# Spacing the layer-3 gathers on the GpSimd queue with small scratch memsets

A Trainium2 kernel in raw Bass, reviewed for correctness before it was run.

## The reference

~~~python
import numpy as np
import jax
import jax.numpy as jnp
def _softmax(x, axis=-1):
    return jax.nn.softmax(x, axis=axis)
def _gelu(x):
    return jax.nn.gelu(x, approximate=True)
def _silu(x):
    return jax.nn.silu(x)
def _sigmoid(x):
    return jax.nn.sigmoid(x)
def _layernorm(x, axis=-1, eps=1e-5):
    m = jnp.mean(x, axis=axis, keepdims=True)
    v = jnp.var(x, axis=axis, keepdims=True)
    return (x - m) / jnp.sqrt(v + eps)
def _scatter_add(tgt, idx, src, axis=0):
    return tgt.at[idx].add(src)
def _segment_sum(src, seg, n):
    return jax.ops.segment_sum(src, seg, n)
kernel_name = 'mk_adj_resnorm_d4_adj_128_c7d676'
def setup_inputs(seed: int = 0):
    np.random.seed(seed)
    _w = jnp.asarray
    def _rec_inputs():
        import jax
        import jax.numpy as jnp
        _gk = jax.random.key(seed)
        x = -0.000929 + 1 * jax.random.normal(jax.random.fold_in(_gk, 1), (2708, 128), jnp.float32)
        _a = jax.random.bernoulli(jax.random.fold_in(_gk, 2), 0.0014771, (2708, 2708))
        _a = jnp.logical_or(_a, jnp.swapaxes(_a, -1, -2))
        _a = jnp.logical_or(_a, jnp.eye(2708, dtype=bool))
        _af = _a.astype(jnp.float32)
        _af = _af * jax.random.uniform(jax.random.fold_in(_gk, 3), (2708, 2708), jnp.float32, 0.05, 1)
        adj = _af
        return x, adj
    x, adj = _rec_inputs()
    def _L0_gnn_setup():
        import jax, jax.numpy as jnp
        import numpy as np
        N = 8192
        F_IN = 128
        F_OUT = 128
        ALPHA = 0.2
        NEG_INF = -9000000000000000.0
        def _signed_adj(key, n, p=0.002):
            r = jax.random.uniform(key, (n, n), dtype=jnp.float32)
            return jnp.where(r < p, 1.0, jnp.where(r > 1.0 - p, -1.0, 0.0)).astype(jnp.float32)
        key = jax.random.key(seed)
        k_h, k_na, k_ea, k_w, k_a = jax.random.split(key, 5)
        h = jax.random.normal(k_h, (N, F_IN), dtype=jnp.float32)
        node_adj = _signed_adj(k_na, N)
        edge_adj = _signed_adj(k_ea, N)
        lim_w = 1.414 * np.sqrt(6.0 / (F_IN + F_OUT))
        W = jax.random.uniform(k_w, (F_IN, F_OUT), dtype=jnp.float32, minval=-lim_w, maxval=lim_w)
        lim_a = 1.414 * np.sqrt(6.0 / (2 * F_OUT + 1))
        a = jax.random.uniform(k_a, (2 * F_OUT, 1), dtype=jnp.float32, minval=-lim_a, maxval=lim_a)
        return {'h': h, 'node_adj': node_adj, 'edge_adj': edge_adj, 'W': W, 'a': a}
    _L0_gnn_all = _L0_gnn_setup()
    _L0_gnn_in = {k: v for k, v in _L0_gnn_all.items() if k in ('W', 'a', )}
    del _L0_gnn_all
    def _L1_gnn_setup():
        import jax, jax.numpy as jnp
        import numpy as np
        N = 8192
        IN_DIM = 128
        OUT_DIM = 128
        EDGE_P = 0.002
        key = jax.random.key(seed)
        k1, k2, k3, k4 = jax.random.split(key, 4)
        H = jax.random.normal(k1, (N, IN_DIM), dtype=jnp.float32)
        A = (jax.random.uniform(k2, (N, N)) < EDGE_P).astype(jnp.float32)
        limit = np.sqrt(6.0 / (IN_DIM + OUT_DIM)).astype(np.float32)
        W = jax.random.uniform(k3, (OUT_DIM, IN_DIM), minval=-limit, maxval=limit, dtype=jnp.float32)
        bound = 1.0 / np.sqrt(IN_DIM)
        b = jax.random.uniform(k4, (OUT_DIM,), minval=-bound, maxval=bound, dtype=jnp.float32)
        return {'H': H, 'A': A, 'W': W, 'b': b}
    _L1_gnn_all = _L1_gnn_setup()
    _L1_gnn_in = {k: v for k, v in _L1_gnn_all.items() if k in ('W', 'b', )}
    del _L1_gnn_all
    def _L2_gnn_setup():
        import jax, jax.numpy as jnp
        import numpy as np
        N, IN_DIM, OUT_DIM, HEADS = (4096, 128, 32, 4)
        EDGE_PROB = 0.015
        key = jax.random.key(seed)
        k1, k2, k3, k4 = jax.random.split(key, 4)
        x = jax.random.normal(k1, (N, IN_DIM), dtype=jnp.float32)
        adj = (jax.random.uniform(k2, (N, N)) < EDGE_PROB).astype(jnp.float32)
        adj = jnp.maximum(adj, jnp.eye(N, dtype=jnp.float32))
        W = jax.random.normal(k3, (IN_DIM, OUT_DIM * HEADS), dtype=jnp.float32) / np.sqrt(IN_DIM).astype(np.float32)
        a = jax.random.normal(k4, (2 * OUT_DIM,), dtype=jnp.float32) / np.sqrt(2 * OUT_DIM).astype(np.float32)
        return {'x': x, 'adj': adj, 'W': W, 'a': a}
    _L2_gnn_all = _L2_gnn_setup()
    _L2_gnn_in = {k: v for k, v in _L2_gnn_all.items() if k in ('W', 'a', )}
    del _L2_gnn_all
    def _L3_gnn_setup():
        import jax, jax.numpy as jnp
        import numpy as np
        LN_EPS = 1e-05
        key = jax.random.key(seed)
        ks = jax.random.split(key, 6)
        N, D = (1024, 128)
        return {'node_feats': jax.random.normal(ks[0], (N, D), dtype=jnp.float32), 'adj': jax.random.uniform(ks[1], (N, N), dtype=jnp.float32), 'msg_w': jax.random.normal(ks[2], (D, 2 * D), dtype=jnp.float32) * 0.05, 'msg_b': jax.random.normal(ks[3], (D,), dtype=jnp.float32) * 0.05, 'upd_w': jax.random.normal(ks[4], (D, 2 * D), dtype=jnp.float32) * 0.05, 'upd_b': jax.random.normal(ks[5], (D,), dtype=jnp.float32) * 0.05, 'ln_w': jnp.ones((D,), dtype=jnp.float32), 'ln_b': jnp.zeros((D,), dtype=jnp.float32)}
    _L3_gnn_all = _L3_gnn_setup()
    _L3_gnn_in = {k: v for k, v in _L3_gnn_all.items() if k in ('msg_w', 'msg_b', 'upd_w', 'upd_b', 'ln_w', 'ln_b', )}
    del _L3_gnn_all
    return {
        "x": x,
        "adj": adj,
        "L0_gnn_W": _L0_gnn_in["W"],
        "L0_gnn_a": _L0_gnn_in["a"],
        "L1_gnn_W": _L1_gnn_in["W"],
        "L1_gnn_b": _L1_gnn_in["b"],
        "L2_gnn_W": _L2_gnn_in["W"],
        "L2_gnn_a": _L2_gnn_in["a"],
        "L3_gnn_msg_w": _L3_gnn_in["msg_w"],
        "L3_gnn_msg_b": _L3_gnn_in["msg_b"],
        "L3_gnn_upd_w": _L3_gnn_in["upd_w"],
        "L3_gnn_upd_b": _L3_gnn_in["upd_b"],
        "L3_gnn_ln_w": _L3_gnn_in["ln_w"],
        "L3_gnn_ln_b": _L3_gnn_in["ln_b"],
    }
def reference(x, adj, L0_gnn_W, L0_gnn_a, L1_gnn_W, L1_gnn_b, L2_gnn_W, L2_gnn_a, L3_gnn_msg_w, L3_gnn_msg_b, L3_gnn_upd_w, L3_gnn_upd_b, L3_gnn_ln_w, L3_gnn_ln_b):
    import jax
    import jax.numpy as jnp
    def _L0_gnn_ref(h, node_adj, edge_adj, W, a):
        import jax, jax.numpy as jnp
        import numpy as np
        N = 8192
        F_IN = 128
        F_OUT = 128
        ALPHA = 0.2
        NEG_INF = -9000000000000000.0
        def _signed_adj(key, n, p=0.002):
            r = jax.random.uniform(key, (n, n), dtype=jnp.float32)
            return jnp.where(r < p, 1.0, jnp.where(r > 1.0 - p, -1.0, 0.0)).astype(jnp.float32)
        hw = h @ W
        pos = (node_adj > 0).astype(hw.dtype)
        neg = (node_adj < 0).astype(hw.dtype)
        h_plus = pos @ hw
        h_minus = neg @ hw
        a1, a2 = (a[:F_OUT], a[F_OUT:])
        e_plus = jax.nn.leaky_relu((h_plus @ a1 + h_minus @ a2)[:, 0], ALPHA)
        e_minus = jax.nn.leaky_relu((h_minus @ a1 + h_plus @ a2)[:, 0], ALPHA)
        scores = jnp.where(edge_adj > 0, e_plus[None, :], NEG_INF)
        scores = jnp.where(edge_adj < 0, e_minus[None, :], scores)
        attn = jax.nn.softmax(scores, axis=1)
        h_prime = attn * edge_adj @ hw
        return h_prime
    def _L1_gnn_ref(H, A, W, b):
        import jax, jax.numpy as jnp
        import numpy as np
        N = 8192
        IN_DIM = 128
        OUT_DIM = 128
        EDGE_P = 0.002
        n = A.shape[0]
        A_t = A + jnp.eye(n, dtype=A.dtype)
        D = A_t.sum(axis=1)
        D_inv = jnp.where(D > 0, D ** (-0.5), jnp.zeros_like(D))
        A_norm = D_inv[:, None] * A_t * D_inv[None, :]
        HW = H @ W.T + b
        return jax.nn.relu(A_norm @ HW)
    def _L2_gnn_ref(x, adj, W, a):
        import jax, jax.numpy as jnp
        import numpy as np
        N, IN_DIM, OUT_DIM, HEADS = (4096, 128, 32, 4)
        EDGE_PROB = 0.015
        n = x.shape[0]
        xp = (x @ W).reshape(n, HEADS, OUT_DIM)
        a_j, a_i = (a[:OUT_DIM], a[OUT_DIM:])
        s_j = jnp.einsum('nhd,d->nh', xp, a_j)
        s_i = jnp.einsum('nhd,d->nh', xp, a_i)
        scale = jnp.float32(1.0 / np.sqrt(OUT_DIM))
        e = (s_i[:, None, :] + s_j[None, :, :]) * scale
        e = e + ((1.0 - adj) * jnp.float32(-1000000000.0))[:, :, None]
        att = jax.nn.softmax(e, axis=1)
        out = jnp.einsum('ijh,jhd->ihd', att, xp)
        return out.reshape(n, HEADS * OUT_DIM)
    def _L3_gnn_ref(node_feats, adj, msg_w, msg_b, upd_w, upd_b, ln_w, ln_b):
        import jax, jax.numpy as jnp
        import numpy as np
        LN_EPS = 1e-05
        D = node_feats.shape[-1]
        s = node_feats @ msg_w[:, :D].T
        d = node_feats @ msg_w[:, D:].T
        messages = jax.nn.gelu(s[:, None, :] + d[None, :, :] + msg_b, approximate=False)
        aggregated = jnp.einsum('ijd,ij->id', messages, adj)
        combined = jnp.concatenate([node_feats, aggregated], axis=-1)
        new_feats = combined @ upd_w.T + upd_b
        h = jax.nn.gelu(new_feats, approximate=False) + node_feats
        mu = jnp.mean(h, axis=-1, keepdims=True)
        var = jnp.var(h, axis=-1, keepdims=True)
        return (h - mu) / jnp.sqrt(var + LN_EPS) * ln_w + ln_b
    x = _layernorm(x + _L0_gnn_ref(x, adj, adj, L0_gnn_W, L0_gnn_a), axis=-1)
    x = _layernorm(x + _L1_gnn_ref(x, adj, L1_gnn_W, L1_gnn_b), axis=-1)
    x = _layernorm(x + _L2_gnn_ref(x, adj, L2_gnn_W, L2_gnn_a), axis=-1)
    x = _layernorm(x + _L3_gnn_ref(x, adj, L3_gnn_msg_w, L3_gnn_msg_b, L3_gnn_upd_w, L3_gnn_upd_b, L3_gnn_ln_w, L3_gnn_ln_b), axis=-1)
    return x
_drawn_inputs = setup_inputs
def setup_inputs(seed=0):
    import zlib
    import numpy as np
    out = dict(_drawn_inputs(seed))
    spreads = {'L3_gnn_ln_w': (1.0, 0.2), 'L3_gnn_ln_b': (0.0, 0.1)}
    factors = {'L3_gnn_upd_b': 3.414}
    for name, (base, spread) in spreads.items():
        noise = np.random.default_rng([zlib.crc32(name.encode()), seed]).standard_normal(out[name].shape)
        drawn = base * np.exp(spread * noise) if base else spread * noise
        out[name] = jnp.asarray(drawn.astype(out[name].dtype))
    for name, factor in factors.items():
        out[name] = (out[name] * factor).astype(out[name].dtype)
    return out
~~~

## The kernel before

This version passed the check below.

Parts that the change does not touch are left out, as marked.

~~~python
from contextlib import ExitStack
import concourse.bass as bass
from concourse import mybir
F32 = mybir.dt.float32
BF16 = mybir.dt.bfloat16
I32 = mybir.dt.int32
U32 = mybir.dt.uint32
ALU = mybir.AluOpType
ACT = mybir.ActivationFunctionType
AX = mybir.AxisListType
P = 128
D = 128
HEADS, HD = 4, 32
SLOPE = 0.2
EPS = 1e-5
NEG_INF = 9.0e15
BANK = 512
NB = 22
SEGS = 6
SEG = 452
W2 = D + HEADS
RING = 9
ROWS = 2
EARLY = 4
FIRST = 5
AHEAD = 15
LATE = 14
TAIL = 7
TAIL1 = 5
TOP = 7
CAP = 4
EDGE = 3 * SEGS * 8 + 1
LISTED = EDGE + 128
EW = LISTED + 128
GROUPS2 = [(0, 4), (4, 4), (8, 4), (12, 4), (16, 3), (19, 2), (21, 1)]
QUEUE3 = 6
MSLOTS = 10
SUMS = 7 - CAP
LEAD3 = 3
SLOT_BANK = 2
PAIRS = 11
PAIR, SECOND = 246, 120
OWN = (SECOND, PAIR - SECOND)
KM, KO = 14, 24
O1, O2, O3 = 2 * D + 1, D + HEADS, 3 * D
W3 = D
def wait_apart(eng, always, waits):
    waits = [(s, v if isinstance(v, int) else eng.to_reg(v)) for s, v in waits if not (isinstance(v, int) and v == 0)]
    eng.wait_ge(always, 1)
    for s, v in waits:
        eng.wait_ge(s, v)
class Steps:
    def __init__(self, eng, sem, per_call=0, always=None):
        self.eng, self.sem, self.per_call, self.always = eng, sem, per_call, always
        self.base, self.count = 0, 0
    def call(self, n):
        assert self.count in (0, self.per_call), self.count
        self.base, self.count = n * self.per_call, 0
    def done(self, instruction, apart=False):
        instruction.then_inc(self.sem, 1)
        self.count += 1
        if apart:
            wait_apart(self.eng, self.always, [(self.sem, self.base + self.count)])
        else:
            self.eng.wait_ge(self.sem, self.base + self.count)
def build(nc, x, xT, adj, adjT, w0, w0T, a0, w1T, b1, w2, w2T, a2, wsT, wdT, msg_b, u1T, u2T, upd_b, ln_w, ln_b, out):
    N = x.shape[0]
    LAST = N - P * (NB - 1)
    assert N == PAIR * (PAIRS - 1) + SECOND + P and 0 < LAST < P and SEGS * SEG >= N > (SEGS - 1) * SEG
    def dram(name, shape):
        return nc.dram_tensor(name, shape, F32).ap()
    near0 = dram("near0", (N, D))
    own1 = dram("own1", (N, O1))
    near2, near2f = dram("near2", (N, W2)), dram("near2f", (N, D))
    own2 = dram("own2", (N, O2))
    near3 = dram("near3", (N, W3))
    own3 = dram("own3", (N, O3))
    epem = [dram(f"e{c}", (N, 1)) for c in range(2)]
    sj = [dram(f"sj{c}", (N, 1)) for c in range(HEADS)]
    ctx = ExitStack()
    with ctx:
        def sb(name, shape, dt=F32, life=ctx):
            return life.enter_context(nc.sbuf_tensor(name, shape, dt))
        def sem(name):
            return ctx.enter_context(nc.semaphore(name))
        def flat(buffer, at, n, w):
            return buffer[:, :, :].rearrange("p a b -> p (a b)")[:, at:at + n * w].rearrange("p (n w) -> p n w", w=w)
        def rn(n):
            return P if n < NB - 1 else LAST
        chunks = [(c, min(BANK, N - c)) for c in range(0, N, BANK)]
        CH = len(chunks)
        def blocks_of(c):
            return list(range(4 * c, min(4 * c + 4, NB)))
        def mm(pe, dst, lhsT, rhs, start, stop):
            return pe.matmul(dst, lhsT, rhs, start=start, stop=stop, skip_group_check=True)
        ident, ones = sb("ident", [P, P]), sb("ones", [P, P])
        others, before = sb("others", [P, P]), sb("before", [P, P])
        owned = sb("owned", [P, NB])
        iota = sb("iota", [P, CAP * P])
        places = sb("places", [P, SEGS * 8])
        offs = sb("offs", [P, SEGS * 8])
        ecol = sb("ecol", [P, CAP])
        selz = sb("selz", [P, 4])
        eps = sb("eps", [P, 1])
        w0T_s, w0a, w1T_s = sb("w0T_s", [P, D]), sb("w0a", [P, D + 1]), sb("w1T_s", [P, D])
        w2c = sb("w2c", [P, D + 2 * HEADS])
        a0_s, a2_s = sb("a0_s", [P, 1]), sb("a2_s", [P, 2 * HEADS])
        w3c, u2T_s = sb("w3c", [P, 3 * D]), sb("u2T_s", [P, D])
        b1_b, b3_b = sb("b1_b", [P, D]), sb("b3_b", [P, 2 * D])
        lnw_b, lnb_b = sb("lnw_b", [P, D]), sb("lnb_b", [P, D])
        wa_sum, thr = sb("wa_sum", [P, 1]), sb("thr", [P, 1])
        flag = sb("flag", [P, 1], I32)
        X = sb("X", [P, NB, D])
        hwu = sb("hwu", [P, NB, W2])
        edges = sb("edges", [P, NB, 2 * SEGS * 8])
        lrow = sb("lrow", [P, NB])
        T8, diag = sb("T8", [P, NB, 8]), sb("diag", [P, NB])
        IX = sb("IX", [P, NB, TOP], I32)
        posf = sb("posf", [P, NB, TOP])
        uf = sb("uf", [P, 2, NB])
        u3 = sb("u3", [P, NB, 4], BF16)
        w3 = sb("w3", [P, NB, 32], BF16)
        zd = sb("zd", [P, NB, 2])
        ee = sb("ee", [P, 2, NB])
        emx, gm = sb("emx", [P, 2]), sb("gm", [2, 3])
        gsum = sb("gsum", [P, 2])
        nmx0 = sb("nmx0", [P, 1])
        wts = sb("wts", [P, 3, NB])
        dinv = sb("dinv", [P, 2, NB])
        rz0 = sb("rz0", [P, 2, NB])
        st6 = sb("st6", [P, 4, 6])
        mv = sb("mv", [P, NB, 2])
        std = sb("std", [P, NB])
        rstd = sb("rstd", [P, NB])
        nmr = sb("nmr", [P, NB])
        cnt = sb("cnt", [P, NB])
        negs = sb("negs", [P, NB])
        rowid = sb("rowid", [P, NB])
        wf = sb("wf", [P, 3, NB])
        WIX = sb("WIX", [P, NB], I32)
        rank = sb("rank", [P, 6, NB])
        bad, badv = sb("bad", [P, 8]), sb("badv", [P, 4, NB])
        bads = sb("bads", [P, 1])
        life = ExitStack()
        ring = sb("ring", [P, RING, N], life=life)
        binT = sb("binT", [P, 2, N], BF16, life=life)
        rows = sb("rows", [P, ROWS, N], life=life)
        xT_s = sb("xT_s", [P, NB * D], life=life)
        accT = sb("accT", [P, 2, BANK], life=life)
        tt = sb("tt", [P, 2, 4, D], life=life)
        xcT = sb("xcT", [P, 2, BANK], life=life)
        V64 = sb("V64", [P, 2, SEGS * 8], life=life)
        I64 = sb("I64", [P, 2, SEGS * 8], U32, life=life)
        pos8 = sb("pos8", [P, 2, 8], U32, life=life)
        j64 = sb("j64", [P, SEGS * 8], life=life)
        look = sb("look", [P, TOP, SEGS * 8], life=life)
        found = sb("found", [P, TOP], life=life)
        life.close()
        hw1 = xT_s[:, :].rearrange("p (n d) -> p n d", d=D)
        w2T_s = accT[:, 0, 0:D]
        zsb = xcT
        life = ExitStack()
        pd3 = sb("pd3", [P, NB, D], life=life)
        x3T = sb("x3T", [P, NB, P], life=life)
        layer2_life = ExitStack()
        G2 = sb("G2", [P, NB, D], life=layer2_life)
        sum2 = sb("sum2", [P, 2, 4, D], life=layer2_life)
        layer2_life.close()
        Go = sb("Go", [P, 2, CAP, D], life=life)
        agg = sb("agg", [P, 2, D], life=life)
        msgo, aggS = sb("msgo", [P, 2, CAP, D], life=life), sb("aggS", [P, 2, 2 * P], life=life)
        hh, xb = sb("hh", [P, 2, D], life=life), sb("xb", [P, 2, D], life=life)
        t3, yo = sb("t3", [P, 2, D], life=life), sb("yo", [P, 2, 2, D], life=life)
        A = sb("A", [P, CAP, 2 * P], life=life)
        sb("to_ring_4", [P, 4 * N - 2 * NB * D - 40 * D], life=life)
        E2 = sb("E2", [P, NB, EW], life=life)
        G3 = sb("G3", [P, QUEUE3, TOP + 1, D], life=life)
        sb("to_rows", [P, (RING + 1) * N - 4 * N - NB * EW - QUEUE3 * (TOP + 1) * D], life=life)
        ranks_life = ExitStack()
        more = sb("more", [P, 2, NB, SEGS * 8], life=ranks_life)
        ranks_life.close()
        M = sb("M", [P, MSLOTS, CAP * P], life=life)
        Mh = sb("Mh", [P, 2, CAP * P], life=life)
        listed = sb("listed", [P, CAP, EDGE], life=life)
        ownL = sb("ownL", [P, 2, CAP, D], life=life)
        entry, erow = sb("entry", [P, 11, CAP, 2], life=life), sb("erow", [P, 11, CAP], life=life)
        IO = sb("IO", [P, 11, CAP], I32, life=life)
        life.close()
        life = ExitStack()
        g_xT = sb("g_xT", [P, N], life=life)
        u1_b = sb("u1_b", [P, N], life=life)
        junk = sb("junk", [P, N], life=life)
        grows = sb("grows", [P, 4, N], life=life)
        cols = sb("cols", [P, 2, N], life=life)
        G = sb("G", [P, KO, W2], life=life)
        prodg = sb("prodg", [P, KO, D], life=life)
        zero = sb("zero", [1, P + BANK], life=life)
        a0g = sb("a0g", [P, 2], life=life)
        wag, wa1 = sb("wag", [P, 2, P], life=life), sb("wa1", [P, 2], life=life)
        xo = sb("xo", [P, D], life=life)
        Z, rz, gnmx = sb("Z", [P, HEADS], life=life), sb("rz", [P, HEADS], life=life), sb("gnmx", [P, HEADS], life=life)
        zz, ez, ge = sb("zz", [P, 4], life=life), sb("ez", [P, 2], life=life), sb("ge", [P, 2], life=life)
        dpos, dsum = sb("dpos", [P, 1], life=life), sb("dsum", [P, 1], life=life)
        t, t2 = sb("t", [P, D], life=life), sb("t2", [P, D], life=life)
        gst6, gmv, gstd, grstd = (sb("gst6", [P, 6], life=life), sb("gmv", [P, 2], life=life), sb("gstd", [P, 2], life=life),
                                  sb("grstd", [P, 1], life=life))
        xTb, hwm, o1 = sb("xTb", [P, P], life=life), sb("hwm", [P, D], life=life), sb("o1", [P, O1], life=life)
        in2, in3 = sb("in2", [P, O2], life=life), sb("in3", [P, O3], life=life)
        n3t, o3, yt = sb("n3t", [P, W3], life=life), sb("o3", [P, O3], life=life), sb("yt", [P, D], life=life)
        st6g, mvg = sb("st6g", [P, PAIRS, 6], life=life), sb("mvg", [P, NB, 2], life=life)
        stdg, rstdg = sb("stdg", [P, NB], life=life), sb("rstdg", [P, NB], life=life)
        tg, x2T = sb("tg", [P, PAIRS, D], life=life), sb("x2T", [P, PAIRS, D], life=life)
        life.close()
        GP = PAIRS
        own1_all = flat(grows, 0, NB, O1)
        n2t = flat(grows, NB * O1, NB, W2)
        o2t = flat(cols, 0, NB, O2)
        ps = ctx.enter_context(nc.psum_tensor("ps", [P, 8 * BANK], F32))
        def bank(b, at=0, width=BANK):
            return ps[:, b * BANK + at:b * BANK + at + width]
        acc = ps[:, 6 * BANK:6 * BANK + D]
        trn = ps[:, 6 * BANK + D:6 * BANK + 2 * D]
        prj = ps[:, 7 * BANK:8 * BANK]
        slot_weights = bank(SLOT_BANK, 0, NB * 8).rearrange("p (n k) -> p n k", k=8)
        list_bank = ps[:, (8 - CAP) * BANK:8 * BANK].rearrange("p (k e) -> p k e", e=BANK)
        threes = [(q, min(3, GP - q)) for q in range(0, GP, 3)]
        def yps(g):
            return ps[:, 3 * g * BANK:3 * g * BANK + GP * D].rearrange("p (q d) -> p q d", d=D)
        def p2ps(c, m):
            at, w = (6 + c % 2) * BANK, D + 2 * HEADS
            return ps[:, at:at + m * w].rearrange("p (q w) -> p q w", w=w)
        s_const = sem("s_const")
        s_near = sem("s_near")
        s_w, s_x, s_w2, s_diag, s_xl = sem("s_w"), sem("s_x"), sem("s_w2"), sem("s_diag"), sem("s_xl")
        s_ring = [sem(f"s_ring{b}") for b in range(RING)]
        s_rows = [sem(f"s_rows{b}") for b in range(ROWS)]
        s_later = [sem(f"s_later{b}") for b in range(ROWS)]
        s_n2, s_n3, s_out = sem("s_n2"), sem("s_n3"), [sem("s_out_a"), sem("s_out_b")]
        s_g = [sem(f"s_g{b}") for b in range(8)]
        s_go = [sem("s_go_a"), sem("s_go_b")]
        k_set = sem("k_set")
        (p_wa, p_hw, p_e, p_ecol, p_gm, p_w2a) = (sem("p_wa"), sem("p_hw"), sem("p_e"), sem("p_ecol"),
                                                              sem("p_gm"), sem("p_w2a"))
        p_l0, p_z, p_sum, p_hw1, p_l1 = sem("p_l0"), sem("p_z"), sem("p_sum"), sem("p_hw1"), sem("p_l1")
# ... lines 245 to 357 left out
        TURNS = -(-N // KO)
        GTAIL = N - KO * (TURNS - 1)
# ... lines 360 to 688 left out
        SLOTS = CH + 4
# ... lines 690 to 692 left out
            return min(NB, p + 1 + max(0, p - (MAIN0 - (TAIL + 1))))
        NG3 = NB // 2
        def pair3(g):
            return (2 * g, 2 * g + 1) if g < NG3 - 1 else (2 * g + 1, 2 * g)
        def turn3(n):
            return 2 * (n // 2) + pair3(n // 2).index(n)
        def first_slot(n):
            return 0 if n < NB - 1 else TOP
        past2 = [16 * count for first, count in GROUPS2] + [0]
        @block.sync
        def _(sp):
            sp.dma_start(w0T_s[:, :], w0T).then_inc(s_w, 16)
            sp.dma_start(a0_s[:, :], a0[0:D, :]).then_inc(s_w, 16)
            sp.dma_start(w0a[:, 0:D], w0).then_inc(s_w, 16)
            sp.dma_start(xT_s[:, 0:N], xT).then_inc(s_x, 16)
            def load_ring(j):
                sp.dma_start(ring[0:rn(j), j % RING, :], adjT[j * P:j * P + rn(j), :]).then_inc(s_ring[j % RING], 16)
            def load_rows(n):
                if n >= ROWS:
                    sp.wait_ge(v_row, n - ROWS + 1)
                sp.dma_start(rows[0:rn(n), n % ROWS, :], adj[n * P:n * P + rn(n), :]).then_inc(s_rows[n % ROWS], 16)
            for j in range(NB):
                if j >= RING:
                    sp.wait_ge(c_sg, j - RING + 1)
                load_ring(j)
                if j in (1, 4, 9, 13):
                    load_rows((1, 4, 9, 13).index(j))
                if j == NB - 8:
                    sp.wait_ge(c_hw, 8)
                    sp.dma_start(bass.AP(near0.tensor, 0, [[D, P], [P * D, NB - 1], [1, D]]), hwu[:, 0:NB - 1, 0:D]).then_inc(s_near, 16)
                    sp.dma_start(near0[P * (NB - 1):N, :], hwu[0:LAST, NB - 1, 0:D]).then_inc(s_near, 16)
            sp.dma_start(X[:, 0:NB - 1, :], bass.AP(x.tensor, 0, [[D, P], [P * D, NB - 1], [1, D]])).then_inc(s_xl, 16)
            sp.dma_start(X[0:LAST, NB - 1, :], x[P * (NB - 1):N, :]).then_inc(s_xl, 16)
            for p in range(NB - RING):
                sp.wait_ge(p_l0, p + 1)
                sp.wait_ge(c_sg, NB + p + 1)
                load_ring(NB - RING - 1 - p)
            for j in range(RING, NB):
                sp.wait_ge(p_l1, j - RING + 1)
                sp.wait_ge(c_neg, j - RING + 1)
                load_ring(j)
            for c in range(CH):
                blocks = blocks_of(c)
                sp.wait_ge(c_pr, c + 1)
                full = [n for n in blocks if n < NB - 1]
                sp.dma_start(bass.AP(near2f.tensor, blocks[0] * P * D, [[D, P], [P * D, len(full)], [1, D]]),
                             hwu[:, blocks[0]:blocks[0] + len(full), 0:D]).then_inc(s_n2, 16)
                if NB - 1 in blocks:
                    sp.dma_start(near2f[P * (NB - 1):N, :], hwu[0:LAST, NB - 1, 0:D]).then_inc(s_n2, 16)
            for g, (first, count) in enumerate(GROUPS2):
                sp.wait_ge(c_d, g + 1)
                if first < NB - 1:
                    sp.dma_start(bass.AP(near3.tensor, first * P * D, [[D, P], [P * D, count], [1, D]]),
                                 pd3[:, first:first + count, 0:D]).then_inc(s_n3, 16)
                else:
                    sp.dma_start(near3[P * (NB - 1):N, :], pd3[0:LAST, NB - 1, 0:D]).then_inc(s_n3, 16)
            for g in range(NG3):
                sp.wait_ge(v_out, g + 1)
                for i in range(2):
                    n = 2 * g + i
                    sp.dma_start(out[n * P:n * P + rn(n), :], yo[0:rn(n), g % 2, i, :]).then_inc(s_out[g % 2], 16)
            sp.wait_ge(s_out[0], 32 * (NG3 - NG3 // 2))
            sp.wait_ge(s_out[1], 32 * (NG3 // 2))
            general_if_needed(sp, general_sp)
        @block.gpsimd
        def _(pool):
            pool.memset(ident[:, :], 0.0).then_inc(k_set, 1)
            pool.memset(others[:, :], 1.0).then_inc(k_set, 1)
            pool.memset(before[:, :], 1.0).then_inc(k_set, 1)
            pool.memset(owned[:, :], 1.0).then_inc(k_set, 1)
            pool.iota(iota[:, :], pattern=[[1, CAP * P]], base=0, channel_multiplier=0,
                      allow_small_or_imprecise_dtypes=True).then_inc(k_set, 1)
            pool.iota(places[:, :], pattern=[[1, SEGS * 8]], base=0, channel_multiplier=0,
                      allow_small_or_imprecise_dtypes=True).then_inc(k_set, 1)
            pool.iota(offs[:, :], pattern=[[SEG, SEGS], [0, 8]], base=0, channel_multiplier=0,
                      allow_small_or_imprecise_dtypes=True).then_inc(k_set, 1)
            pool.iota(ecol[:, :], pattern=[[P, CAP]], base=1, channel_multiplier=1,
                      allow_small_or_imprecise_dtypes=True).then_inc(k_set, 1)
            pool.iota(rowid[:, :], pattern=[[P, NB]], base=0, channel_multiplier=1,
                      allow_small_or_imprecise_dtypes=True).then_inc(k_set, 1)
            pool.wait_ge(v_set, 1)
            pool.iota(lrow[:, 0:NB:2], pattern=[[0, NG3]], base=0, channel_multiplier=1,
                      allow_small_or_imprecise_dtypes=True).then_inc(k_set, 1)
            pool.iota(lrow[:, 1:NB:2], pattern=[[0, NG3]], base=P, channel_multiplier=1,
                      allow_small_or_imprecise_dtypes=True).then_inc(k_set, 1)
            pool.wait_ge(k_set, 11)
            pool.affine_select(out=others[:, :], in_=others[:, :], compare_op=ALU.not_equal, fill=0.0, base=0,
                               pattern=[[-1, P]], channel_multiplier=1).then_inc(k_set, 1)
            pool.affine_select(out=ident[:, :], in_=ident[:, :], compare_op=ALU.not_equal, fill=1.0, base=0,
                               pattern=[[-1, P]], channel_multiplier=1).then_inc(k_set, 1)
            pool.affine_select(out=before[:, :], in_=before[:, :], compare_op=ALU.is_gt, fill=0.0, base=0,
                               pattern=[[1, P]], channel_multiplier=-1).then_inc(k_set, 1)
            for h, blocks in ((0, owned[:, 0:NB:2]), (1, owned[:, 1:NB - 1:2])):
                pool.affine_select(out=blocks, in_=blocks, compare_op=ALU.is_gt, fill=0.0, base=OWN[h],
                                   pattern=[[0, PAIRS - h]], channel_multiplier=-1).then_inc(k_set, 1)
            def all_begun(so_far):
                if so_far:
                    pool.wait_ge(o_g, so_far)
            def gather(dst, table, index, signal):
                pool.indirect_dma_start(out=dst, out_offset=None, in_=table,
                                        in_offset=bass.IndirectOffsetOnAxis(ap=index, axis=0), engine_sem=o_g).then_inc(signal, 16)
            for dst, src in [(w2c[:, 0:D], w2), (w2T_s, w2T), (w1T_s[:, :], w1T), (w3c[:, 0:D], wdT),
                             (w3c[:, D:2 * D], wsT), (w3c[:, 2 * D:3 * D], u1T), (u2T_s[:, :], u2T),
                             (b1_b[:, :], b1.partition_broadcast(P)), (b3_b[:, 0:D], msg_b.partition_broadcast(P)),
                             (b3_b[:, D:2 * D], upd_b.partition_broadcast(P)),
                             (lnw_b[:, :], ln_w.partition_broadcast(P)), (lnb_b[:, :], ln_b.partition_broadcast(P))]:
                pool.dma_start(dst, src).then_inc(s_w2, 16)
            for c in range(2):
                for g in range(HEADS):
                    pool.dma_start(a2_s[HD * g:HD * g + HD, HEADS * c + g:HEADS * c + g + 1],
                                   a2[HD * c:HD * c + HD].rearrange("(d a) -> d a", a=1)).then_inc(s_w2, 16)
            pool.memset(found[:, :], 0.0)
            for n in range(NB):
                r = rn(n)
                if n + ROWS < EARLY:
                    pool.wait_ge(v_pos, n + 1)
                elif n + ROWS < NB:
                    pool.wait_ge(v_row, n + 1)
                    pool.dma_start(rows[0:rn(n + ROWS), n % ROWS, :],
                                   adj[(n + ROWS) * P:(n + ROWS) * P + rn(n + ROWS), :]).then_inc(s_later[n % ROWS], 16)
                    pool.wait_ge(v_pos, n + 1)
                else:
                    pool.wait_ge(v_pos, n + 1)
                lk = Steps(pool, o_look)
                lk.base = n * 9
                lk.done(pool.tensor_tensor(look[0:r, :, :], places[0:r, :].unsqueeze(1).broadcast_to([r, TOP, SEGS * 8]),
                                           posf[0:r, n, :].unsqueeze(2).broadcast_to([r, TOP, SEGS * 8]), ALU.subtract))
                lk.done(pool.tensor_scalar(look[0:r, :, :], look[0:r, :, :], 0.0, None, ALU.is_equal))
                lk.done(pool.tensor_tensor(look[0:r, :, :], look[0:r, :, :],
                                           edges[0:r, n, 0:SEGS * 8].unsqueeze(1).broadcast_to([r, TOP, SEGS * 8]), ALU.mult))
                for width in (24, 12, 6, 3):
                    lk.done(pool.tensor_tensor(look[0:r, :, 0:width], look[0:r, :, 0:width], look[0:r, :, width:2 * width], ALU.add))
                lk.done(pool.tensor_tensor(look[0:r, :, 0], look[0:r, :, 0], look[0:r, :, 1], ALU.add))
                lk.done(pool.tensor_tensor(found[0:r, :], look[0:r, :, 0], look[0:r, :, 2], ALU.add))
                pool.tensor_copy(IX[0:r, n, :], found[0:r, :]).then_inc(o_ix, 1)
            pool.wait_ge(s_n2, 16 * (CH + 1))
            for g, (first, count) in enumerate(GROUPS2):
                pool.wait_ge(v_win, 1)
                for n in range(first, first + count):
                    gather(G2[0:rn(n), n, :], near2f[:, :], WIX[0:rn(n), n:n + 1], s_g[g])
            pool.wait_ge(s_n3, 16 * len(GROUPS2))
            for g in range(NG3):
                pool.wait_ge(v_list, g + 1)
                if g >= 2:
                    pool.wait_ge(v_opre, g - 1)
                for k in range(CAP):
                    gather(Go[:, g % 2, k, :], near3[:, :], IO[:, g, k:k + 1], s_go[g % 2])
                for n in range(2 * g, min(2 * g + 2, NB - 1)):
                    if n < LEAD3:
                        pool.wait_ge(c_d, len(GROUPS2))
                    else:
                        pool.wait_ge(v_agg, n - LEAD3 + 1)
                    for k in range(TOP):
                        gather(G3[0:rn(n), n % QUEUE3, k, :], near3[:, :], IX[0:rn(n), n, k:k + 1], s_g[n % QUEUE3])
        @block.scalar
        def _(act):
            act.wait_ge(v_set, 1)
            for g in range(8):
                act.wait_ge(p_hw, g + 1)
                n = 3 * g
                m, r = (3, P) if g < 7 else (1, LAST)
                act.activation(hwu[0:r, n:n + m, 0:D + 1], bank(6 + g % 2, 0, m * (D + 1))[0:r, :].rearrange("p (q w) -> p q w", w=D + 1),
                               ACT.Copy).then_inc(c_hw, 1)
            for j in range(NB):
                act.wait_ge(s_ring[j % RING], in_first(j))
                if j >= 2:
                    act.wait_ge(p_e, j - 1)
                act.activation(binT[0:rn(j), j % 2, :], ring[0:rn(j), j % RING, :], ACT.Sign).then_inc(c_sg, 1)
            act.dma_start(diag[:, 0:NB - 1], bass.AP(adj.tensor, 0, [[N + 1, P], [P * (N + 1), NB - 1], [1, 1]]),
                          allow_slow_non_contiguous=True).then_inc(s_diag, 16)
            act.dma_start(diag[0:LAST, NB - 1:NB], bass.AP(adj.tensor, P * (NB - 1) * (N + 1), [[N + 1, LAST], [1, 1]]),
                          allow_slow_non_contiguous=True).then_inc(s_diag, 16)
            act.wait_ge(v_e, 4)
            act.activation(wts[:, 0, :], ee[:, 0, :], ACT.Exp, bias=nmx0[:, 0:1]).then_inc(c_w, 1)
            act.wait_ge(c_w, 1)
            act.wait_ge(s_near, 32)
            def scale_hw(p):
                j = NB - 1 - p
                act.activation(hwu[0:rn(j), j, 0:D], hwu[0:rn(j), j, 0:D], ACT.Copy, scale=wts[0:rn(j), 0, j:j + 1]).then_inc(c_hws, 1)
            def sign0(p):
                j = NB - 1 - p
                act.wait_ge(s_ring[j % RING], in_layer0(j))
                if p >= 2:
                    act.wait_ge(p_z, p - 1)
                act.activation(binT[0:rn(j), p % 2, :], ring[0:rn(j), j % RING, :], ACT.Sign).then_inc(c_sg, 1)
            scale_hw(0)
            scale_hw(1)
            for p in range(NB):
                if p + 2 < NB:
                    scale_hw(p + 2)
                sign0(p)
            def acc_copy(past, c, func):
                at, m = chunks[c]
                act.wait_ge(p_tail, past + c + 1)
                if c >= 2:
                    act.wait_ge(p_t, past + c - 1)
                act.activation(accT[:, c % 2, 0:m], ps[:, at:at + m], func).then_inc(c_acc, 1)
            def deviations(past, c):
                b = blocks_of(c)
                act.wait_ge(v_mv, past + c + 1)
                act.activation(std[:, b[0]:b[-1] + 1], mv[:, b[0]:b[-1] + 1, 1], ACT.Sqrt, bias=eps[:, 0:1]).then_inc(c_std, 1)
            def normal(past, c):
                act.wait_ge(v_nm, past + c + 1)
                for q, n in enumerate(blocks_of(c)):
                    last = act.activation(X[0:rn(n), n, :], tt[0:rn(n), c % 2, q, :], ACT.Identity, bias=nmr[0:rn(n), n:n + 1],
                                          scale=rstd[0:rn(n), n:n + 1])
                last.then_inc(c_x, 1)
            def transposed_copy(past, c, free, per_chunk):
                act.wait_ge(p_xT, past + c + 1)
                if c >= 2:
                    act.wait_ge(free, per_chunk * (c - 1))
                m = chunks[c][1]
                act.activation(xcT[:, c % 2, 0:m], bank(c, 0, m), ACT.Copy).then_inc(c_xT, 1)
            def projected1(c):
                act.wait_ge(p_hw1, c + 1)
                act.wait_ge(v_rs, 2)
                for q, n in enumerate(blocks_of(c)):
                    scale = dinv[0:rn(n), 1, n:n + 1] if n < AHEAD else 1.0
                    last = act.activation(hw1[0:rn(n), n, :], bank(c, q * D, D)[0:rn(n), :], ACT.Copy, scale=scale)
                last.then_inc(c_hw1, 1)
            def scaled_late():
                act.wait_ge(v_rs, 3)
                act.activation(dinv[:, 0, AHEAD:NB], dinv[:, 0, AHEAD:NB], ACT.Sqrt, bias=ones[:, 0:1]).then_inc(c_dinv, 1)
                act.wait_ge(v_rs, 4)
                act.wait_ge(c_hw1, CH)
                for n in range(AHEAD, NB):
                    last = act.activation(hw1[0:rn(n), n, :], hw1[0:rn(n), n, :], ACT.Copy, scale=dinv[0:rn(n), 1, n:n + 1])
                last.then_inc(c_hw1, 1)
            for s in range(SLOTS):
                if s == 0:
                    act.wait_ge(p_z, NB)
                    act.activation(zsb[:, 0, :], bank(6), ACT.Copy).then_inc(c_zs, 1)
                    act.activation(zsb[0:32, 1, :], bank(7)[0:32, :], ACT.Copy).then_inc(c_zs, 1)
                    act.activation(zsb[32:64, 1, 0:chunks[5][1]], bank(7, 0, chunks[5][1])[32:64, :], ACT.Copy).then_inc(c_zs, 1)
                    act.wait_ge(v_rs, 1)
                    act.activation(dinv[:, 0, 0:AHEAD], dinv[:, 0, 0:AHEAD], ACT.Sqrt, bias=ones[:, 0:1]).then_inc(c_dinv, 1)
                if 0 <= s - 3 < CH:
                    transposed_copy(0, s - 3, p_hw1, 1)
                if 0 <= s - 4 < CH:
                    projected1(s - 4)
                if 0 <= s - 2 < CH:
                    deviations(0, s - 2)
                    normal(0, s - 2)
                if s < CH:
                    acc_copy(0, s, ACT.Copy)
            for j in range(NB):
                if j == LATE:
                    scaled_late()
                act.wait_ge(s_ring[j % RING], in_layer1(j))
                if j >= 2:
                    act.wait_ge(c_neg, j - 1)
                act.activation(binT[0:rn(j), j % 2, :], ring[0:rn(j), j % RING, :], ACT.Relu, scale=-1.0,
                               accum_out=negs[0:rn(j), j:j + 1]).then_inc(c_neg, 1)
            def projected2(c):
                b = blocks_of(c)
                act.wait_ge(p_pr, c + 1)
                full = [n for n in b if n < NB - 1]
                last = act.activation(hwu[:, full[0]:full[-1] + 1, 0:D],
                                      bank(6 + c % 2, 0, len(full) * D).rearrange("p (q w) -> p q w", w=D), ACT.Copy)
                if NB - 1 in b:
                    last = act.activation(hwu[0:LAST, NB - 1, 0:D], bank(6 + c % 2, len(full) * D, D)[0:LAST, :], ACT.Copy)
                last.then_inc(c_pr, 1)
            for s in range(SLOTS):
                if 0 <= s - 2 < CH:
                    deviations(CH, s - 2)
                    normal(CH, s - 2)
                if 0 <= s - 3 < CH:
                    transposed_copy(CH, s - 3, p_pr, 1)
                if 0 <= s - 4 < CH:
                    projected2(s - 4)
                if s < CH:
                    acc_copy(CH, s, ACT.Relu)
            def deviations2(g):
                first, count = GROUPS2[g]
                b = slice(first, first + count)
                act.wait_ge(v_mv, 2 * CH + g + 1)
                act.activation(std[:, b], mv[:, b, 1], ACT.Sqrt, bias=eps[:, 0:1]).then_inc(c_std, 1)
            deviations2(0)
            for g, (first, count) in enumerate(GROUPS2):
                b, r = slice(first, first + count), rn(first)
                act.wait_ge(p_xT, 2 * CH + g + 1)
                m = sum(rn(n) for n in range(first, first + count))
                act.activation(x3T[:, :, :].rearrange("p n d -> p (n d)")[:, first * P:first * P + m], bank(2 + g % 2, 0, m),
                               ACT.Copy).then_inc(c_xT, 1)
                if g + 1 < len(GROUPS2):
                    deviations2(g + 1)
                act.wait_ge(p_d, g + 1)
                act.activation(pd3[0:r, b, 0:D], bank(g % 2, 0, count * D)[0:r, :].rearrange("p (q w) -> p q w", w=D),
                               ACT.Copy).then_inc(c_d, 1)
            act.wait_ge(v_win, 1)
            act.activation(slot_weights, T8[:, :, :], ACT.Copy).then_inc(c_slots, 1)
            def messages(n):
                act.wait_ge(v_pre, turn3(n) + 1)
                at = G3[0:rn(n), n % QUEUE3, first_slot(n):, :]
                act.activation(at, at, ACT.Gelu).then_inc(c_msg, 1)
# ... lines 988 to 1254 left out
        def _(dve):
# ... lines 1256 to 1328 left out
            BLOCK = SEGS + 1
# ... lines 1330 to 1623 left out
def kernel(**inputs):
# ... lines 1625 to 1629 left out
    D = a["x"].shape[1]
# ... lines 1631 to 1641 left out
    for name, value in laid.items():
        v = _np.ascontiguousarray(value)
        arrays[f"in_{name}_dram"] = v
        args[name] = nc.dram_tensor(f"in_{name}_dram", v.shape, _mybir.dt.from_np(v.dtype), kind="ExternalInput").ap()
    args["out"] = nc.dram_tensor("out_0_dram", a["x"].shape, _mybir.dt.float32, kind="ExternalOutput").ap()
# ... lines 1647 to 1650 left out
~~~

## The change

The layer-3 section of the GpSimd program issues long back-to-back runs of indirect gathers, four into `Go` for each group of two blocks and seven into `G3` for each block but the last. The change puts a short piece of Pool work, a memset of a 128-column scratch slice, after each of these gathers so that their issue is spread out. The scratch `spare` has two halves used in turn, holds no data of the computation and is never read. Indices, tables, destinations and semaphore counts of the gathers stay as they were.

~~~diff
--- before.py
+++ after.py
@@ -100,8 +100,9 @@
         places = sb("places", [P, SEGS * 8])
         offs = sb("offs", [P, SEGS * 8])
         ecol = sb("ecol", [P, CAP])
         selz = sb("selz", [P, 4])
+        spare = sb("spare", [P, 2, P])
         eps = sb("eps", [P, 1])
         w0T_s, w0a, w1T_s = sb("w0T_s", [P, D]), sb("w0a", [P, D + 1]), sb("w1T_s", [P, D])
         w2c = sb("w2c", [P, D + 2 * HEADS])
         a0_s, a2_s = sb("a0_s", [P, 1]), sb("a2_s", [P, 2 * HEADS])
@@ -829,22 +830,26 @@
             for g, (first, count) in enumerate(GROUPS2):
                 pool.wait_ge(v_win, 1)
                 for n in range(first, first + count):
                     gather(G2[0:rn(n), n, :], near2f[:, :], WIX[0:rn(n), n:n + 1], s_g[g])
+            def pause(k):
+                pool.memset(spare[:, k % 2, :], 0.0)
             pool.wait_ge(s_n3, 16 * len(GROUPS2))
             for g in range(NG3):
                 pool.wait_ge(v_list, g + 1)
                 if g >= 2:
                     pool.wait_ge(v_opre, g - 1)
                 for k in range(CAP):
                     gather(Go[:, g % 2, k, :], near3[:, :], IO[:, g, k:k + 1], s_go[g % 2])
+                    pause(k)
                 for n in range(2 * g, min(2 * g + 2, NB - 1)):
                     if n < LEAD3:
                         pool.wait_ge(c_d, len(GROUPS2))
                     else:
                         pool.wait_ge(v_agg, n - LEAD3 + 1)
                     for k in range(TOP):
                         gather(G3[0:rn(n), n % QUEUE3, k, :], near3[:, :], IX[0:rn(n), n, k:k + 1], s_g[n % QUEUE3])
+                        pause(k)
         @block.scalar
         def _(act):
             act.wait_ge(v_set, 1)
             for g in range(8):
~~~

## The check

The check is the build for the chip, then a run in the instruction-level simulator with its race detector on. The run must end, and the outputs must be finite and agree with the reference within bounds. The ways it can end:

A. it passes
B. a data race: two accesses to the same memory (SBUF, PSUM or DRAM) that nothing orders, a PSUM bank conflict among them
C. a semaphore race: a wait that different increments can meet, or an increment or clear that is not ordered with a wait and can change what the wait sees
D. deadlock or hang: instructions wait on each other for ever, whether the build finds the cycle, the simulator stops, or the run times out
E. NaN or inf turns up in an output or on the way
F. wrong values: finite, but they differ from the reference by more than the check allows
G. a read of memory that was never written or still holds another tile's data, or an access out of bounds
H. the build refuses the kernel: no space, an operand or instruction that the hardware rules do not allow, or a check of the builder such as low-precision accumulation
I. the chip stops the program with an error

## The review, before the run

**What changed.** There is one new persistent tensor, `spare` [128, 2, 128] fp32. A helper `pool.memset(spare[:, k % 2, :], 0.0)` is called after every `Go` and `G3` gather. It increments nothing, and nothing waits for it.

**Space.** The persistent tensors come to about 12,400 words per partition. The first `life` group is the largest: `ring` 24,372, `binT` 2,708, `rows` 5,416, `xT_s` 2,816 and the rest, about 38,980 words. Together that is about 205.5 KB. `spare` adds 1,024 bytes, giving about 206.6 KB. The Trainium skill's SBUF page leaves about 208 KiB (212,992 bytes) after the descriptor scratch, so it fits even with some padding per tensor.

**Overlays.** `spare` is allocated before every `life` group. All overlaid groups therefore move by the same 1,024 bytes, and pads such as `to_ring_4` and `to_rows` keep their relations. `spare` shares bytes with no other buffer.

**Semaphores.** The memsets carry no `then_inc`, so `s_go`, `s_g` and `o_g` keep their counts. No wait is added, so there is no new cycle. C and D look closed.

**Values.** `spare` is never read. The gathers keep their tables, indices and guards (`v_list`, `v_opre`, `v_agg`, `c_d`). A GpSimd memset of fp32 SBUF is legal and is already used for `ident`. E, F, G and H have nothing to start from.

**Ordering of the memsets among themselves.** This is the place that deserves the least trust. In group g = 0 the Pool stream is:

- gather `Go` k=0, memset slot 0
- gather k=1, memset slot 1
- gather k=2, memset slot 0 again
- gather k=3, memset slot 1 again

There is no wait of any kind between the first and second writes of slot 0. The gathers do increment `o_g` through `engine_sem=o_g`, but this loop never waits on `o_g`; `all_begun` is defined and not called here.

The `G3` loop is tighter. TOP is 7, so k runs 0..6 and ends on slot 0, and the next block starts at k=0 on slot 0. Two successive memsets then hit the same half, so alternation does not even separate neighbours. The waits between blocks (`v_agg`, `c_d`, `v_list`, `v_opre`) concern other engines' work and do not cover the memset just before them.

Does same-engine program order suffice for a write after a write? The kernel's own code suggests that it does not under this check. In the layer-1 loop, ScalarE writes `binT[0:rn(j), j % 2, :]` only as a throwaway result beside `accum_out=negs`. PE is not shown reading `binT` there. Yet ScalarE waits on its own counter before reusing a half: `if j >= 2: act.wait_ge(c_neg, j - 1)`. That is much the same pattern, two halves written in turn by one engine, but there with a completion wait.

The `look`/`found` chain also waits after nearly every Pool step through `Steps.done`. The existing unsignalled `pool.memset(found[:, :], 0.0)` is no counterexample. `found` is next written only after eight waits on later Pool completions.

The Trainium skill's GPSIMD page says that completion gates only whatever waits on the instruction's semaphore, not the next Pool instruction. On silicon the same core would write the same zeros in order, so no harm would show. A detector that wants a semaphore edge between conflicting writes would still report the pair. The likely first report is the k=2 memset against the k=0 memset in the first `Go` run.

**What would clear it.** If the detector treats identical-range writes of one in-order engine as ordered, nothing else here fails and the kernel passes.

Chances: A 0.19, B 0.75, C 0.01, D 0.01, E 0.005, F 0.01, G 0.005, H 0.015, I 0.005.

Forecast: B.

## The result

The version failed with a data race.

~~~text
RaceCondition: Single-core race (core 0)
WRITE(spare) without proper synchronization with prior op WRITE(spare) which is Pool instruction #304, but this WRITE is only synchronized with Pool instructions through #280.
Prior Instruction I-1363 :  PL Memset out=[dt.float32@spare_set:[[256, 128], [1, 128]]] mode=Const constant=0 
Current Instruction I-1371 :  PL Memset out=[dt.float32@spare_set:[[256, 128], [1, 128]]] mode=Const constant=0 
~~~

## The repair

A later version passed the same check. Against the failing version:

~~~diff
--- before.py
+++ after.py
@@ -1,9 +1,10 @@
+import itertools
 from contextlib import ExitStack
 import concourse.bass as bass
 from concourse import mybir
 F32 = mybir.dt.float32
 BF16 = mybir.dt.bfloat16
 I32 = mybir.dt.int32
 U32 = mybir.dt.uint32
 ALU = mybir.AluOpType
 ACT = mybir.ActivationFunctionType
@@ -825,36 +826,40 @@
                     lk.done(pool.tensor_tensor(look[0:r, :, 0:width], look[0:r, :, 0:width], look[0:r, :, width:2 * width], ALU.add))
                 lk.done(pool.tensor_tensor(look[0:r, :, 0], look[0:r, :, 0], look[0:r, :, 1], ALU.add))
                 lk.done(pool.tensor_tensor(found[0:r, :], look[0:r, :, 0], look[0:r, :, 2], ALU.add))
                 pool.tensor_copy(IX[0:r, n, :], found[0:r, :]).then_inc(o_ix, 1)
             pool.wait_ge(s_n2, 16 * (CH + 1))
             for g, (first, count) in enumerate(GROUPS2):
                 pool.wait_ge(v_win, 1)
                 for n in range(first, first + count):
                     gather(G2[0:rn(n), n, :], near2f[:, :], WIX[0:rn(n), n:n + 1], s_g[g])
-            def pause(k):
-                pool.memset(spare[:, k % 2, :], 0.0)
+            pauses = itertools.count()
+            def pause():
+                k = next(pauses)
+                if k >= 2:
+                    pool.wait_ge(o_look, 9 * NB + k - 1)
+                pool.memset(spare[:, k % 2, :], 0.0).then_inc(o_look, 1)
             pool.wait_ge(s_n3, 16 * len(GROUPS2))
             for g in range(NG3):
                 pool.wait_ge(v_list, g + 1)
                 if g >= 2:
                     pool.wait_ge(v_opre, g - 1)
                 for k in range(CAP):
                     gather(Go[:, g % 2, k, :], near3[:, :], IO[:, g, k:k + 1], s_go[g % 2])
-                    pause(k)
+                    pause()
                 for n in range(2 * g, min(2 * g + 2, NB - 1)):
                     if n < LEAD3:
                         pool.wait_ge(c_d, len(GROUPS2))
                     else:
                         pool.wait_ge(v_agg, n - LEAD3 + 1)
                     for k in range(TOP):
                         gather(G3[0:rn(n), n % QUEUE3, k, :], near3[:, :], IX[0:rn(n), n, k:k + 1], s_g[n % QUEUE3])
-                        pause(k)
+                        pause()
         @block.scalar
         def _(act):
             act.wait_ge(v_set, 1)
             for g in range(8):
                 act.wait_ge(p_hw, g + 1)
                 n = 3 * g
                 m, r = (3, P) if g < 7 else (1, LAST)
                 act.activation(hwu[0:r, n:n + m, 0:D + 1], bank(6 + g % 2, 0, m * (D + 1))[0:r, :].rearrange("p (q w) -> p q w", w=D + 1),
                                ACT.Copy).then_inc(c_hw, 1)
~~~

## Which parts matter

Each of these was run through the same check:

- only the part of the repair at lines 1 to 1 (from `from contextlib import ExitStack`) of the failing version: failed with a data race, as before

## Why

**The fault.** The lines are `pool.memset(spare[:, k % 2, :], 0.0)` and its two call sites `pause(k)`. The memset carries no `then_inc`, so no wait can count its own completion; a wait on a later Pool increment or an explicit drain could cover it. `spare` has two halves, so in the first `Go` run of g = 0 the call with k = 2 writes the half that the call with k = 0 wrote. Between them stand two gathers and the k = 1 memset, and no wait. The gathers do increment `o_g`, but this loop never waits on `o_g`.

**How the message comes about.** The detector names two memsets on `spare`, both from the Pool program. It says that the second is ordered only behind Pool instructions through #280, while the first is #304.

The gap of 24 can be counted out if each gather counts once and waits count nothing. After the last `IX` copy come 22 gathers into `G2` (one per block), one gather into `Go`, then the first memset: 22 + 1 + 1 = 24. That makes #280 the last `IX` copy, which signals `o_ix`, and #304 the k = 0 memset. The k = 2 memset is then the first that rewrites its half. The names I-1363 and I-1371 are 8 apart, which fits two trips of equal length. This placement is an inference: the same count from the start of the Pool program, over the lines printed, gives 275 for that copy, and the remaining 5 are not explained.

If #280 is that copy, the knowledge through it must come by way of another engine that had seen `o_ix`, since the Pool program has no wait on `o_ix`; the wait on `v_list` is a likely route. The lines that would show this are left out.

**What removes it.** Two lines do the work together:

- `.then_inc(o_look, 1)` makes each memset's completion visible.
- `pool.wait_ge(o_look, 9 * NB + k - 1)` makes memset k wait for memset k − 2. The look chain leaves `o_look` at 9 × 22 = 198. Memsets 0 to k − 2 add k − 1. So memset 2 waits for 199, which is memset 0 done.

The running counter `next(pauses)` is needed as well. It keeps the halves alternating over all 11 × 4 + 21 × 7 = 191 calls, and it supplies the semaphore target. With the old per-loop k, a `G3` run ends on k = 6 and the next begins on k = 0. Both are half 0, so two neighbours would share a half, and a wait for the call before the last would not cover them.

`import itertools` only serves `itertools.count()`. Run alone it failed with a data race as before, so it cures nothing by itself. The rewrite of `pause` without the import was not run; as printed it would lack the name `itertools`.

**Cure or silence.** The repair adds real ordering between the two writes. No result depended on that ordering, since `spare` is read in no line shown and both writes store zero.

**Not settled.** Nothing shows whether the detector would accept a smaller form, such as a single half with a wait for the immediately preceding memset (not run). Nor does anything shown tell what the pauses, with or without the new waits, do to the timing.

## On a chip

Most likely only the checker objects. By the Trainium skill's GPSIMD page each core serves the same 16 partitions in every instruction and starts the next one after finishing its own share, so here the same core writes the same zeros over the same bytes. The code shown never reads `spare`; this rests on that page and the code, not on a chip run.

## The review in hindsight

The forecast was right. The pair it expected was "the k=2 memset against the k=0 memset in the first `Go` run". The instruction numbers fit that pair, by the inference above.

The deciding step was to list the Pool stream for g = 0 and ask what orders the two writes of half 0, instead of trusting the alternation. It noted that `o_g` is incremented but not waited on in this loop.

It then looked for signs of what the detector demands in code that had already passed. It found `act.wait_ge(c_neg, j - 1)` before ScalarE reuses a half of `binT`, and closed the apparent counterexample, the unsignalled `pool.memset(found[:, :], 0.0)`, by the waits that follow it. It also saw that k = 6 and the next k = 0 share a half, which explains the running counter in the repair. No real flaw stands out.

## What to carry to other kernels

A scratch buffer that nobody reads is still memory to the race detector: here two writes of it from the GpSimd queue were reported, although they store the same constant, and the version that passed put a completion increment and a wait between them. When filler instructions are added to a queue, ask of each whether it signals and what the next writer of the same bytes waits for. Alternating between two halves without a wait only moves the conflict two calls apart. Where the index restarts in each loop, check whether the last call of one run and the first of the next land on the same half.
